# A change to a kernel

A Trainium2 kernel in raw Bass. Each change is traced through the code before it is run; then its result is given, and at the end why.

## The inputs

The reference program's inputs, by name, type and shape:

~~~text
L0_attn_inputs: float32 [8, 512, 256]
L0_attn_W_qkv: float32 [256, 4096]
L0_attn_W_out: float32 [2048, 256]
L0_ffn_alpha: float32 []
L0_ffn_w_gate: float32 [256, 8]
L0_ffn_b_gate: float32 [8]
L0_ffn_W1m: float32 [256, 1024]
L0_ffn_b1m: float32 [1024]
L0_ffn_W2m: float32 [1024, 256]
L0_ffn_b2m: float32 [256]
L0_ffn_W1e: float32 [8, 256, 1024]
L0_ffn_b1e: float32 [8, 1024]
L0_ffn_W2e: float32 [8, 1024, 256]
L0_ffn_b2e: float32 [8, 256]
L1_attn_W_write: float32 [256, 256]
L1_attn_W_read: float32 [256, 256]
L1_attn_decay: float32 [4]
L1_attn_log_alpha: float32 [4]
L1_ffn_g1: float32 [256]
L1_ffn_g2: float32 [256]
L1_ffn_wq: float32 [256, 256]
L1_ffn_wk: float32 [256, 64]
L1_ffn_wv: float32 [256, 64]
L1_ffn_wo: float32 [256, 256]
L1_ffn_gate: float32 [256, 4]
L1_ffn_w1: float32 [4, 256, 768]
L1_ffn_w2: float32 [4, 768, 256]
L1_ffn_w3: float32 [4, 256, 768]
~~~

## The kernel

This version passes the check below. Parts that the changes do not touch are left out, as marked.

~~~python
from contextlib import ExitStack
import concourse.bass as bass
import numpy as np
from concourse import mybir
F32 = mybir.dt.float32
F32R = mybir.dt.float32r
U32 = mybir.dt.uint32
ALU = mybir.AluOpType
ACT = mybir.ActivationFunctionType
AX = mybir.AxisListType
ds = bass.ds
P = 128
B, S, D = 8, 512, 256
KT = D // P
TT = S // P
# ... lines 16 to 18 left out
KVH = 16
HD = 64
def hold(ctx, nc, spent=None):
# ... lines 22 to 25 left out
    def sem(name):
        held = ctx.enter_context(nc.semaphore(name))
        if spent is not None:
            spent.append(held)
        return held
    return sb, ps, sem
def wait_alone(engine, semaphore, value, ticks):
    engine.wait_ge(semaphore, value)
    engine.sem_inc(ticks, 1)
# ... lines 35 to 41 left out
def layernorm_phase(nc, x_dram, ident, xh, xl, xsum, acc, w_gate, b_gate, alpha, row_sb, coef_sb, spent):
    XR = 3
    with ExitStack() as ctx:
        sb, ps, sem = hold(ctx, nc, spent)
# ... lines 46 to 57 left out
        at = sb("gt_at", [B, 8], U32)
# ... lines 59 to 95 left out
        def _(pool):
            pool.memset(ident[:], 0.0).then_inc(id_done, 1)
            pool.wait_ge(id_done, 1)
            pool.affine_select(out=ident[:], in_=ident[:], compare_op=ALU.not_equal, fill=1.0, base=0,
# ... lines 100 to 108 left out
        def _(dve):
# ... lines 110 to 132 left out
            count = [0]
            def link(ins):
                count[0] += 1
                ins.then_inc(chain, 1)
                dve.wait_ge(chain, count[0])
# ... lines 138 to 194 left out
        def _(pe):
            pe.wait_ge(id_done, 2)
            for n in range(B):
# ... lines 198 to 201 left out
                for k in range(KT):
                    for i in range(TT):
                        ins = pe.transpose(xT_ps[n % 3][k][:, P * i:P * i + P], x_in[n % XR][:, i, P * k:P * k + P], ident[:])
# ... lines 205 to 210 left out
def network_phase(nc, x_dram, w1_all, w2_all, b1_all, b2_all, ident, rows, coef, w1_early, w2_early, early_loaded,
                  xh_dram, xl_dram, acc, x1_dram, spent):
    R = B * NF
    with ExitStack() as ctx:
        sb, ps, sem = hold(ctx, nc)
# ... lines 216 to 253 left out
        pool_ticks, sp_ticks = sem("nw_pool_ticks"), sem("nw_sp_ticks")
# ... lines 255 to 258 left out
        def _(sp):
# ... lines 260 to 288 left out
            with sp.Fori(0, B // 2) as pair:
                for bp in range(2):
                    b = pair * 2 + bp
                    for f in range(NF):
                        r = pair * (2 * NF) + (bp * NF + f)
                        par = (NF * bp + f) % 2
                        wait_alone(sp, w_low, r * MT + MT, sp_ticks)
                        load_weights((r + 2) % R, par)
                        wait_alone(sp, gelued, r * MT + 1, sp_ticks)
                        wait_alone(sp, b_sum, r + 1, sp_ticks)
                        load_biases((r + 1) % R, 1 - par)
                        if f == 0:
                            wait_alone(sp, added, b * 2 + 2, sp_ticks)
                            sp.dma_start(x1_view[ds((b + (B - 1)) % B, 1)].rearrange("b p i d -> p (b i) d"), x_nat[:])\
                                .then_inc(stored, 16)
                        if f == 1:
                            wait_alone(sp, stored, b * 16 + 16, sp_ticks)
                            load_nat(b)
                    wait_alone(sp, hid_ready, b * (NF * MT) + NF * MT, sp_ticks)
# ... lines 308 to 316 left out
        def pieces(par, m):
            c = slice(m * P, m * P + P)
# ... lines 319 to 321 left out
        def _(pool):
            def split_high(count, par, m):
                for raw, high, _ in pieces(par, m):
                    ins = pool.tensor_scalar(high, raw, 1.0, 1.0, ALU.mult, ALU.mult)
                ins.then_inc(w_high, 1)
            pool.wait_ge(early_loaded, 32)
            for m in range(LEAD):
                if m == MT // 2:
                    pool.wait_ge(raw_loaded[0], 48)
                raw, high, low = pieces(0, m)[1]
                pool.tensor_scalar(high, raw, 1.0, 1.0, ALU.mult, ALU.mult).then_inc(w2_first, 1)
                if m < LEAD // 2:
                    pool.wait_ge(w2_first, m + 1)
                    pool.tensor_tensor(low, raw, high.bitcast(F32), ALU.subtract).then_inc(w2_rest, 1)
# ... lines 336 to 338 left out
            with pool.Fori(0, B // 2) as pair:
                for bp in range(2):
                    for f in range(NF):
                        r = pair * (2 * NF) + (bp * NF + f)
                        par = (bp * NF + f) % 2
                        for m in range(MT):
                            U = r * MT + m
                            if m == MT - LEAD:
                                wait_alone(pool, raw_loaded[1 - par],
                                           (pair * NF + (bp * NF + f + 1) // 2) * 48 + 48, pool_ticks)
                                wait_alone(pool, unit_done, r * MT + SLOTS, pool_ticks)
                            split_high(U + (LEAD + 1), par if m < MT - LEAD else 1 - par, (m + LEAD) % MT)
        @block.scalar
        def _(act):
# ... lines 353 to 358 left out
            for m in range(LEAD):
                raw, high, _ = pieces(0, m)[0]
                act.activation(high, raw, ACT.Copy).then_inc(w1_first, 1)
            with act.Fori(0, B // 2) as pair:
# ... lines 363 to 384 left out
        def _(dve):
            def first_low(m, which, count):
                dve.wait_ge(count, m + 1)
                raw, high, low = pieces(0, m)[which]
                return dve.tensor_tensor(low, raw, high.bitcast(F32), ALU.subtract)
# ... lines 390 to 394 left out
            def split_low(count, par, m):
                dve.wait_ge(w_high, count)
                for raw, high, low in pieces(par, m):
                    ins = dve.tensor_tensor(low, raw, high.bitcast(F32), ALU.subtract)
                ins.then_inc(w_low, 1)
            def mix(b, b_before):
                dve.wait_ge(gated, b + 1)
                for k in range(KT):
                    ins = dve.tensor_tensor(zT[:, k, :], zT[:, k, :], acc[:, k, ds(b_before * S, S)], ALU.mult)
# ... lines 404 to 415 left out
            with dve.Fori(0, B // 2) as pair:
# ... lines 417 to 451 left out
        def _(pe):
            pe.sem_inc(unit_done, SLOTS)
            def hidden_sums(U, pair, c):
# ... lines 455 to 459 left out
                w = slice(m * P, m * P + P)
# ... lines 461 to 465 left out
            def output_sums(U, c):
# ... lines 467 to 473 left out
                for k in range(KT):
                    w = slice(k * P, k * P + P)
# ... lines 476 to 480 left out
            def turn(b, half):
# ... lines 482 to 485 left out
                for i in range(2):
                    for k in range(KT):
                        at = (2 * half + i) * P
                        ins = pe.transpose(z_ps[:, i * D + k * P:i * D + k * P + P], zT[:, k, at:at + P], ident[:])
# ... lines 490 to 492 left out
            with pe.Fori(0, B // 2) as pair:
# ... lines 494 to 501 left out
def head_attention_phase(nc, w_heads, wo_heads, slopes, ident, xh, xl, acc, xh_dram, xl_dram, row_sb, coef_sb,
                         rows_dram, coef_dram, rows, coef, w1_all, w2_all, w1_early, w2_early, early_loaded, spent):
    with ExitStack() as ctx:
        sb, ps, sem = hold(ctx, nc, spent)
        rel = sb("at_rel", [P, S])
        slope_sb = sb("at_slope", [P, 2 * KVH])
        bias = sb("at_bias", [P, 2, S])
        w_raw = [sb(f"at_w_raw{i}", [P, KT, 256]) for i in range(2)]
        wo_raw = [sb(f"at_wo_raw{i}", [P, D]) for i in range(2)]
        wh, wl = (sb(f"at_w{x}", [P, KT, 256], F32R) for x in "hl")
        woh, wol = (sb(f"at_wo{x}", [P, D], F32R) for x in "hl")
        qst = [sb(f"at_q{i}", [P, 2, S], F32R) for i in range(2)]
        k_twice = [sb(f"at_k_twice{i}", [P, 2, S], F32R) for i in range(2)]
        vT = sb("at_vT", [P, S])
        v = [sb(f"at_v{i}", [P, TT, HD]) for i in range(2)]
# ... lines 517 to 526 left out
        m_ps = [ps(f"at_m_ps{i}") for i in range(3)]
# ... lines 528 to 534 left out
        w_split = sem("at_w_split")
        wo_split = sem("at_wo_split")
        w_chain = sem("at_w_chain")
        scaled = sem("at_scaled")
        proj = sem("at_proj")
        scored = sem("at_scored")
        turned = sem("at_turned")
        summed = sem("at_summed")
        q_high = sem("at_q_high")
        k_high = sem("at_k_high")
        vT_out = sem("at_vT_out")
        exped = sem("at_exped")
        o_high = sem("at_o_high")
        odd_out = sem("at_odd_out")
        even_out = sem("at_even_out")
        biased = sem("at_biased")
        masked = sem("at_masked")
        recips = sem("at_recips")
# ... lines 553 to 558 stand in the diff
            return (j + TT - 1) % TT
        def turned_half(half):
            return t_ps[half][:].rearrange("p (h k q) -> p h k q", h=2, q=HD)
        def turned_at(j):
            qt = block_of(j)
            return slice(qt % 2 if qt < 2 else 0, (qt % 2 if qt < 2 else 0) + qt + 1)
        def score_at(j):
# ... lines 566 to 576 stand in the diff
        @block.sync
        def _(sp):
            sp.dma_start(slope_sb[:], slopes).then_inc(slope_loaded, 16)
            for i in range(2):
                sp.dma_start(w_raw[i][:], w_heads[i]).then_inc(w_loaded[i], 16)
                sp.dma_start(wo_raw[i][:], wo_heads[i]).then_inc(w_loaded[i], 16)
            def copy_k(count, par):
                sp.wait_ge(proj_out, count)
                sp.dma_start(k_twice[par][HD:P, :, :].bitcast(F32), k_twice[par][0:HD, :, :].bitcast(F32))\
                    .then_inc(k_copied[par], 16)
            sp.dma_start(rows_dram, row_sb[:]).then_inc(gate_out, 16)
            sp.dma_start(coef_dram, coef_sb[:]).then_inc(gate_out, 16)
# ... lines 589 to 592 left out
            sp.dma_start(coef[:], coef_dram.rearrange("(a b) f -> a (b f)", a=1).broadcast_to([P, B * NF]))\
                .then_inc(gate_back, 16)
            sp.wait_ge(gate_back, 32)
            row = sp.value_load(rows[0:1, 0:1], min_val=0, max_val=E0)
            sp.dma_start(w1_early[:], w1_all[ds(row, 1)].rearrange("e (k p) h -> p (e k) h", p=P)).then_inc(early_loaded, 16)
            sp.dma_start(w2_early[:], w2_all[ds(row, 1), 0:HID // 2].rearrange("e (m p) d -> p (e m) d", p=P))\
                .then_inc(early_loaded, 16)
            with sp.Fori(0, KVH // 2) as jj:
                for jp in range(2):
                    j = jj * 2 + jp
                    with sp.Fori(0, PAIRS) as pair:
                        for par in range(2):
# ... lines 605 to 611 stand in the diff
                    sp.dma_start(wo_raw[jp][:], wo_heads[ds((j + 2) % KVH, 1)].rearrange("a p n -> p (a n)"))\
                        .then_inc(w_loaded[jp], 16)
            sp.wait_ge(early_loaded, 32)
            sp.wait_ge(spilled, 32 * B)
            for i in range(2):
                sp.wait_ge(w_loaded[i], 32 * (KVH // 2 + 1))
                sp.wait_ge(k_copied[i], 16 * (KVH * B // 2 + 1))
        @block.gpsimd
        def _(pool):
            pool.iota(rel[:], [[-1, S]], base=S - P, channel_multiplier=1,
                      allow_small_or_imprecise_dtypes=True).then_inc(consts, 1)
            pool.wait_ge(consts, 1)
            pool.affine_select(out=rel[:], in_=rel[:], compare_op=ALU.is_ge, fill=BIG, base=S - P,
                               pattern=[[-1, S]], channel_multiplier=1).then_inc(consts, 1)
            def split(hi, lo, raw, n):
                pool.tensor_scalar(hi, raw, 1.0, 1.0, ALU.mult, ALU.mult).then_inc(w_chain, 1)
                pool.wait_ge(w_chain, n + 1)
                return pool.tensor_tensor(lo, raw, hi.bitcast(F32), ALU.subtract)
            def scale(t, j):
                wait_alone(pool, recips, t * TT + (j + 1), pool_ticks)
                for u in (2 * j, 2 * j + 1):
                    p = p_sb[:, u, 0:(block_of(j) + 1) * P]
                    pool.tensor_scalar(p, p, recip[:, u:u + 1], 1.0, ALU.mult, ALU.mult).then_inc(scaled, 1)
            def body(t):
# ... lines 636 to 643 stand in the diff
                for jp in range(2):
                    j = jj * 2 + jp
# ... lines 646 to 659 stand in the diff
        def _(act):
            def take_q(count, par):
                act.wait_ge(proj, count)
                act.activation(qst[par][:, 0, :], m_ps[1 - par][:], ACT.Copy, scale=-HD ** -0.5).then_inc(q_high, 1)
# ... lines 664 to 670 stand in the diff
                act.wait_ge(masked, n * 8 + (u + 3))
                act.activation(p_sb[:, u, 0:N], p_sb[:, u, 0:N], ACT.Exp, bias=nmax[:, u:u + 1],
                               scale=-1.0, accum_out=total[:, u:u + 1]).then_inc(exped, 1)
            def turn_out(n, j, par):
                qt = block_of(j)
                act.wait_ge(turned, n * TT + (3 if j == 1 else j + 1))
                act.activation(pT[par][:, :, 0:qt + 1, qt * P + HD:qt * P + P], turned_half(1)[:, :, turned_at(j), :],
                               ACT.Copy).then_inc(odd_out, 1)
            def take_o(n, par):
                act.wait_ge(summed, n + 1)
# ... lines 681 to 704 stand in the diff
                    turn_out(t, 3, par)
                    for u in range(4, 8):
                        exps(t + 1, u)
            take_o(KVH * B, 1)
        @block.vector
        def _(dve):
            dve.sem_inc(even_out, 1)
            dve.sem_inc(masked, 2)
            for tile in (woh, wol):
                dve.tensor_copy(tile[:], acc[:, 0, 0:D])
            dve.memset(v[1][:], 0.0)
            dve.memset(pT[1][:], 0.0).then_inc(zeroed, 1)
            dve.wait_ge(slope_loaded, 16)
            dve.wait_ge(consts, 2)
            def set_bias(j, first, count):
                for h in range(2):
                    at = h if first else ds((j * 2 + h) % (2 * KVH), 1)
                    slope = slope_sb[:, h:h + 1] if first else slope_sb[:, at]
                    dve.tensor_scalar(bias[:, h, :], rel[:], slope, None, ALU.mult).then_inc(biased, 1)
                dve.wait_ge(biased, count)
            def q_rest(n, par):
                dve.wait_ge(q_high, n + 1)
                dve.scalar_tensor_tensor(out=qst[par][:, 1, :], in0=m_ps[1 - par][:], scalar=-HD ** -0.5,
                                         in1=qst[par][:, 0, :].bitcast(F32), op0=ALU.mult, op1=ALU.subtract)\
                    .then_inc(proj_out, 1)
            def k_rest(n, par):
                dve.wait_ge(k_high, n + 1)
                dve.tensor_tensor(k_twice[par][0:HD, 1, :], m_ps[par][0:HD, :], k_twice[par][0:HD, 0, :].bitcast(F32),
# ... lines 733 to 739 stand in the diff
                wait_alone(dve, scored, n * 8 + (6 if 2 <= u < 6 else u + 1), dve_ticks)
                dve.tensor_tensor_reduce(out=p_sb[:, u, 0:N], in0=s_ps[u % 2][:, score_at(u // 2)],
                                         in1=bias[:, u % 2, S - N:S], scale=1.0, scalar=BIG, op0=ALU.add,
                                         op1=ALU.min, accum_out=nmax[:, u:u + 1]).then_inc(masked, 1)
            def invert(n, j):
                dve.wait_ge(exped, n * 8 + (2 * j + 2))
                dve.reciprocal(recip[:, 2 * j:2 * j + 2], total[:, 2 * j:2 * j + 2]).then_inc(recips, 1)
            def turn_out(n, j, par):
                qt = block_of(j)
                dve.wait_ge(turned, n * TT + (3 if j == 1 else j + 1))
                dve.tensor_copy(pT[par][:, :, 0:qt + 1, qt * P:qt * P + HD], turned_half(0)[:, :, turned_at(j), :])\
                    .then_inc(even_out, 1)
            def add_out(n, par, b, m, skipped=0):
                dve.wait_ge(proj, out_count(n, m) + (-skipped))
                at = acc[:, m, ds(b * S, S)]
                dve.tensor_tensor(at, m_ps[2 if m else par][:], at, ALU.add).then_inc(proj_out, 1)
            def rest_o(n, par):
                dve.wait_ge(o_high, n + 1)
                dve.tensor_tensor(ol[par][:], o_ps[:], oh[par][:].bitcast(F32), ALU.subtract).then_inc(o_low, 1)
            def body(t, par, b_before, new_head=None):
                if new_head is not None:
                    dve.wait_ge(masked, t * 8 + 10)
                    set_bias(new_head, False, new_head * 2 + 2)
                turn_out(t, 0, par)
# ... lines 764 to 786 stand in the diff
            values(3, 0)
            k_rest(1, 1)
            q_rest(1, 1)
            for u in range(2 * TT):
                mask(0, u)
            for j in range(3):
                invert(0, j)
            with dve.Fori(0, KVH) as j:
                with dve.Fori(0, PAIRS - 1) as pair:
                    for par in range(2):
                        body(j * B + pair * 2 + par, par, (pair * 2 + (par + B - 1)) % B)
                body(j * B + (B - 2), 0, B - 3)
# ... lines 799 to 805 stand in the diff
                terms = [(wh, xh), (wl, xh), (wh, xl)]
                for i, (weight, x) in enumerate(terms):
                    for k in range(KT):
                        if i == 2 and k == 0 and last is not None:
                            last()
                        ins = pe.matmul(bank[:], weight[:, k, w:w + P], x[:, k, ds(b * S, S)],
                                        start=(i == 0 and k == 0), stop=(i == 2 and k == KT - 1))
                ins.then_inc(proj, 1)
# ... lines 814 to 833 stand in the diff
            def turnable(n, before, upto):
                pe.wait_ge(even_out, n * TT + (before + 1))
                pe.wait_ge(odd_out, n * TT + (before + 1))
                pe.wait_ge(scaled, n * 8 + 2 * upto)
            def score(n, par, j, late=None):
                u, qt = 2 * j, block_of(j)
                at = slice(qt * P, qt * P + P)
                N = (qt + 1) * P
                if j != 2:
                    pe.wait_ge(masked, n * 8 + (u + 2))
                for i, (q, k) in enumerate([(0, 0), (1, 0), (0, 1)]):
                    if i == 2 and late is not None:
                        late()
                    for h in range(2):
                        rows = slice(HD * h, HD * h + HD)
                        ins = pe.matmul(s_ps[h][:, score_at(j)], qst[par][rows, q, at], k_twice[par][rows, k, 0:N],
                                        start=(i == 0), stop=(i == 2))
                        if i == 2:
                            ins.then_inc(scored, 1)
            def turn(j):
                qt = block_of(j)
                for h in range(2):
                    for k in range(qt + 1):
                        for half in range(2):
                            rows = slice(HD * half, HD * half + HD)
                            ins = pe.transpose(turned_half(half)[:, h, turned_at(j).start + k, :],
                                               p_sb[rows, 2 * j + h, k * P:k * P + P], ident[rows, rows])
                ins.then_inc(turned, 1)
            def weigh(n, par, last=None):
                for k in range(TT):
                    if k == TT - 1 and last is not None:
                        last()
                    for h in range(2):
# ... lines 867 to 910 stand in the diff
            pe.wait_ge(proj_out, 5)
            pe.wait_ge(k_copied[1], 16)
            pe.wait_ge(even_out, 1)
# ... lines 914 to 929 stand in the diff
EPS_RMS = 1.1920928955078125e-07
def recurrence_phase(nc, x1_dram, w_write, w_read, decay, log_alpha, ident, y, r1, s_dram):
    with ExitStack() as ctx:
        sb, ps, sem = hold(ctx, nc)
        x_in = [sb(f"rc_x{i}", [P, TT, D]) for i in range(2)]
        stats = sb("rc_stats", [P, TT, 6])
        mv = sb("rc_mv", [P, TT, 2])
        std = sb("rc_std", [P, 2, TT])
        rstd = sb("rc_rstd", [P, TT])
        squares = sb("rc_squares", [P, TT, D])
        sq_sum = sb("rc_sq_sum", [P, TT])
        eps = sb("rc_eps", [P, 2])
# ... lines 942 to 1143 left out
        def _(pe):
            def turn(n, k):
# ... lines 1146 to 1150 left out
                for i in range(TT):
                    ins = pe.transpose(n_ps[k][:, P * i:P * i + P], y[:, n * TT + i, P * k:P * k + P], ident[:])
# ... lines 1153 to 1161 left out
            def dots(n, g, t):
# ... lines 1163 to 1165 left out
                for h in range(2):
                    rows = slice(HD * h, HD * h + HD)
                    pe.matmul(d_ps[t % 2][h][:, 0:WIDTHS[t]], yT[n % 2][rows, g, P * t:P * t + P],
                              yT[n % 2][rows, g, 1 + P * t:1 + S], start=True, stop=True).then_inc(dotted, 1)
            def reads(n, g, i):
# ... lines 1171 to 1175 left out
                for h in range(2):
                    head = 2 * g + h
                    ins = pe.matmul(r_ps[g][HD * h:HD * h + HD, P * i:S], v[n % 2][:, i, HD * head:HD * head + HD],
# ... lines 1179 to 1243 left out
    m, block, half, h, r = np.ix_(range(2), range(2), range(2), range(4), range(QD // 2))
# ... lines 1245 to 1266 left out
def attention_phase(nc, w_proj, w_out, g1, ropes, spreads, ident, y, r1, recip_dram):
    with ExitStack() as ctx:
        sb, ps, sem = hold(ctx, nc)
# ... lines 1270 to 1300 left out
        m_ps = [ps(f"aa_m_ps{i}") for i in range(2)]
# ... lines 1302 to 1353 left out
        def bank_of(n, name):
            return m_ps[PLACE[n, name] % 2]
        def made_by(n, name):
            return PLACE[n, name] + 1
        def out_by(i):
            return BY_ACT[0:i + 1].count(BY_ACT[i])
# ... lines 1360 to 1428 left out
        def _(pool):
# ... lines 1430 to 1439 left out
            for i in range(2):
                for e in range(2):
                    pool.wait_ge(cleared, 2 * i + e + 1)
                    other = slice(64 - 64 * e, P - 64 * e)
                    pool.tensor_copy(k_all[i][other, e, :, :], pT[0][other, :, 0:S]).then_inc(cleared, 1)
            pool.wait_ge(cleared, 5)
            def turn_k(n):
                pool.wait_ge(dve_out, out_by(PLACE[n, "kk"]))
                low = slice(0, P // 2)
# ... lines 1449 to 1452 left out
            def turn_q(n, m):
                count = 14 * n + 7 * m
                low, high = slice(0, P // 2), slice(P // 2, P)
# ... lines 1456 to 1458 left out
                pool.wait_ge(q_turned, count + 2)
                pool.tensor_tensor(turn1[:, m, :], turn1[:, m, :], turn2[:, m, :], ALU.add).then_inc(q_turned, 1)
                pool.wait_ge(q_turned, count + 3)
                pool.tensor_scalar(q_parts[low, m, 0, :], turn1[low, m, :], 1.0, 1.0, ALU.mult, ALU.mult).then_inc(q_turned, 1)
                pool.tensor_scalar(q_parts[high, m, 1, :], turn1[high, m, :], 1.0, 1.0, ALU.mult, ALU.mult).then_inc(q_turned, 1)
                pool.wait_ge(q_turned, count + 5)
                pool.tensor_tensor(q_parts[high, m, 0, :], turn1[low, m, :], q_parts[low, m, 0, :].bitcast(F32), ALU.subtract)\
                    .then_inc(q_turned, 1)
                pool.wait_ge(q_turned, count + 6)
                pool.tensor_tensor(q_parts[low, m, 1, :], turn1[high, m, :], q_parts[high, m, 1, :].bitcast(F32), ALU.subtract)\
                    .then_inc(q_turned, 1)
                pool.wait_ge(q_turned, count + 7)
# ... lines 1471 to 1478 left out
        def _(act):
# ... lines 1480 to 1487 left out
            def take_k(n, g):
                act.wait_ge(made, made_by(n, f"k{g}"))
                for e in range(2):
                    row = slice(64 * e, 64 * e + M_ROW)
                    ins = act.activation(k_all[n % 2][row, e, g, :], bank_of(n, f"k{g}")[row, :], ACT.Copy)
                ins.then_inc(act_out, 1)
# ... lines 1494 to 1513 left out
            def take(job):
# ... lines 1515 to 1520 left out
                if job and job[1][0] == "k" and job[1] != "kk":
                    take_k(job[0], int(job[1][1]))
# ... lines 1523 to 1541 left out
        def _(dve):
            low, high = slice(0, P // 2), slice(P // 2, P)
# ... lines 1544 to 1548 left out
            def take_k(n):
                dve.wait_ge(made, made_by(n, "kk"))
                bank = bank_of(n, "kk")
                dve.tensor_tensor(turn1[low, 2, :], bank[low, :], rope[low, 2, :], ALU.mult)
                dve.tensor_tensor(turn2[low, 2, :], bank[high, :], rope[high, 2, :], ALU.mult).then_inc(dve_out, 1)
            def take_v(n):
                dve.wait_ge(made, made_by(n, "v"))
                dve.tensor_copy(v[n % 2][:, :, :, 0:QD], bank_of(n, "v")[:, 0:TT * KV1 * QD]
                                .rearrange("p (i g d) -> p i g d", g=KV1, d=QD)).then_inc(dve_out, 1)
# ... lines 1558 to 1571 left out
            def part(G):
# ... lines 1573 to 1591 left out
            def take(job):
# ... lines 1593 to 1595 left out
                if name == "kk":
                    take_k(n)
                if name == "v":
                    take_v(n)
# ... lines 1600 to 1607 left out
            for i in range(2):
                dve.tensor_copy(twice[:, i, :], ident[:]).then_inc(set_up, 1)
            take_k(0)
# ... lines 1611 to 1618 left out
            part(0)
# ... lines 1620 to 1624 left out
            for n in range(B):
                for s in range(STEPS1):
                    G, h = group_of(n, s), s % REP
                    if h == 0 and G + 1 < GROUPS:
                        part(G + 1)
# ... lines 1630 to 1651 left out
        def _(pe):
            def bank_free(n, name):
# ... lines 1654 to 1656 left out
            def turn_x(n, k):
                pe.wait_ge(xr_made, n * TT + TT)
                bank_free(n, f"x{k}")
                for i in range(TT):
                    ins = pe.transpose(bank_of(n, f"x{k}")[:, P * i:P * i + P], xr[:, i, P * k:P * k + P], ident[:])
                ins.then_inc(made, 1)
            def project(n, name):
                if name == "kk":
                    pe.wait_ge(act_out, out_by(PLACE[n, "x1"]))
                bank_free(n, name)
                for k in range(KT):
                    ins = pe.matmul(bank_of(n, name)[:], wp[:, k, PROJ[name]:PROJ[name] + P], xrT[:, k, :],
                                    start=(k == 0), stop=(k == KT - 1))
                ins.then_inc(made, 1)
            def project_v(n):
                bank_free(n, "v")
# ... lines 1673 to 1678 left out
            def spread_k(n, g):
                bank_free(n, f"k{g}")
                pe.wait_ge(k_low, n + 1)
                pe.matmul(bank_of(n, f"k{g}")[:], spread[:, 1, g, :], kk[:], start=True, stop=True).then_inc(made, 1)
            def spread_q(n, i):
                bank_free(n, f"p{i}")
# ... lines 1685 to 1688 left out
            def turn_minus(n, g):
                bank_free(n, f"M{g}")
                pe.wait_ge(parted, 2 * (n * KV1 + g) + 2)
                for i in range(TT):
                    ins = pe.transpose(bank_of(n, f"M{g}")[0:2 * REP, i * P:i * P + P],
                                       minus[:, i].rearrange("p h c -> p (h c)").bitcast(F32), ident[:])
                ins.then_inc(made, 1)
            def project_out(n, half):
                pe.wait_ge(normed, 2 * n + 2)
                bank_free(n, f"out{half}")
                for i in range(2):
                    at = (2 * half + i) * P
                    for pair in range(2):
                        ins = pe.matmul(bank_of(n, f"out{half}")[:, i * D:i * D + D], oT[:, pair, at:at + P], wo[:, pair, :],
                                        start=(pair == 0), stop=(pair == 1))
                ins.then_inc(made, 1)
            def score(G, h, i):
                n, g = divmod(G, KV1)
                head = g * REP + h
                N = (i + 1) * P
                done = (G * REP + h) * TT + i
                if h == 0 and i == 0:
                    pe.wait_ge(act_out, out_by(max(PLACE[n, f"k{g}"], PLACE[n, f"p{2 * g}"])))
                if h == 2 and i == 0:
                    pe.wait_ge(act_out, out_by(PLACE[n, f"p{2 * g + 1}"]))
                if done >= 2:
                    pe.wait_ge(masked, done - 1)
                pe.matmul(a_ps[i % 2][:, 0:N], q_all[n % 2][:, head // 2, N - P:N], k_all[n % 2][:, head % 2, g, 0:N],
                          start=True, stop=True).then_inc(scored, 1)
            def piece(n, s, part):
# ... lines 1719 to 1721 left out
                done = (n * STEPS1 + s) * PIECES + part
                if h == 0 and part == 0:
# ... lines 1724 to 1726 left out
                blocks = (((0, 0),), ((1, P), (3, 0)), ((2, 0),))[part]
# ... lines 1728 to 1733 left out
            def weigh(G, k):
                n, g = divmod(G, KV1)
                if k == 0:
                    pe.wait_ge(exped, REP * PIECES * (G + 1))
                    if G > 0:
                        pe.wait_ge(o_out, G)
                for h in range(REP):
                    ins = pe.matmul(o_ps[VP * h:VP * h + VP, k * P:S], v[n % 2][:, k, g, :],
                                    pT[G % 2][:, h, BLOCK_AT[k]:BLOCK_AT[k] + S - k * P], start=(k == 0), stop=(k == TT - 1))
                if k == TT - 1:
                    ins.then_inc(weighed, 1)
            def side(job):
# ... lines 1746 to 1750 left out
                if name == "kk" or name[0] == "q":
                    project(n, name)
# ... lines 1753 to 1760 left out
                if name[0:3] == "out":
                    project_out(n, int(name[3]))
# ... lines 1763 to 1772 left out
            for h in range(REP):
                for i in range(TT):
                    score(0, h, i)
                for name in (("v",), ("q1",), ("k1",), ("p2", "p3", "M0"))[h]:
                    side((0, name))
            for h in range(REP):
                for i in range(TT):
                    score(1, h, i)
# ... lines 1781 to 1783 left out
            for n in range(B):
                for s in range(STEPS1):
# ... lines 1786 to 1788 left out
                    if ahead:
                        score(G + 2, h, 0)
                    side(side_job(n, s, 0))
                    piece(n, s, 1)
                    if ahead:
                        score(G + 2, h, 1)
                    if h == 1 and G > 0:
                        weigh(G - 1, 1)
                    if h == 2 and G > 0:
                        weigh(G - 1, 2)
                        weigh(G - 1, 3)
                    piece(n, s, 2)
                    if ahead:
                        score(G + 2, h, 2)
                    side(side_job(n, s, 1))
                    if h == 0 and G > 0:
                        weigh(G - 1, 0)
                    if ahead:
                        score(G + 2, h, 3)
            for k in range(TT):
                weigh(GROUPS - 1, k)
            for half in range(2):
                project_out(B - 1, half)
# ... lines 1812 to 1815 left out
CH = 2
NT = B * TT
# ... lines 1818 to 1841 left out
        at = t * TT + i
        pool.indirect_dma_start(xg[:, i, :], None, rows_dram, bass.IndirectOffsetOnAxis(places[:, at:at + 1], 0))\
            .then_inc(got, 16)
def routing_phase(nc, g2, gate, tables, ident, y, w1, w3, w2, w13_raw, w2_raw, w_loaded, owner, places, shares, xg, got,
# ... lines 1846 to 1848 left out
    with ExitStack() as ctx:
        sb, ps, sem = hold(ctx, nc)
# ... lines 1851 to 1874 left out
        part = sb("rt_part", [P, 2, CH, NT])
# ... lines 1876 to 1910 left out
        def _(sp):
# ... lines 1912 to 1917 left out
            for b in range(B):
                at = slice(b * TT, b * TT + TT)
# ... lines 1920 to 1957 left out
        def _(dve):
# ... lines 1959 to 1980 left out
            count = [1]
            def link(ins):
                count[0] += 1
                ins.then_inc(chain, 1)
                dve.wait_ge(chain, count[0])
# ... lines 1986 to 2048 left out
            link(dve.tensor_copy(part[:], part_u[:]))
            def each(column, n):
                return column.rearrange("p (n a) -> p n a", a=1).broadcast_to([P, PER, n])
            tile_of, lane_of = (part[:, i].rearrange("p c t -> p (c t)") for i in range(2))
            share_of = weight[:].rearrange("p c t -> p (c t)")
            for j in range(PARTS):
                at = slice(j * PER, j * PER + PER)
# ... lines 2056 to 2073 left out
        def _(pe):
            def turn(b, par):
                pe.wait_ge(normed, b * TT + TT)
                for k in range(KT):
                    for i in range(TT):
                        ins = pe.transpose(y_ps[par][k][:, P * i:P * i + P], yr[:, b * TT + i, P * k:P * k + P], ident[:])
# ... lines 2080 to 2109 left out
def expert_phase(nc, w1, w3, w2, g2, w13_raw, w2_raw, w_loaded, ident, y, owner, places, shares, xg, got, rows_dram,
                 acc_dram, x1_dram, s_dram, out_dram):
    with ExitStack() as ctx:
        sb, ps, sem = hold(ctx, nc)
# ... lines 2114 to 2152 left out
        def pieces(t, m):
            p, c = t % 2, slice(m * P, m * P + P)
# ... lines 2155 to 2157 left out
        def sides(b):
# ... lines 2159 to 2162 left out
            spare = [raw[:].rearrange("p c k (i d) -> p (c k i) d", d=D)[:, n * TT:n * TT + TT, :]
                     for raw in w13_raw for n in range(3)]
# ... lines 2165 to 2204 left out
        def _(act):
            def split_high(t, m):
# ... lines 2207 to 2210 left out
                for raw, high, _ in pieces(t, m):
                    ins = act.activation(high, raw, ACT.Copy)
# ... lines 2213 to 2251 left out
        def _(dve):
            dve.sem_inc(gated, 2)
            dve.wait_ge(g2_loaded, 16)
            def split_low(t, m):
                dve.wait_ge(w_high, t * M1 + m + 1)
                for raw, high, low in pieces(t, m):
                    ins = dve.tensor_tensor(low, raw, high.bitcast(F32), ALU.subtract)
# ... lines 2259 to 2301 left out
        def _(pe):
            def turn_x(t):
# ... lines 2304 to 2306 left out
                for k in range(KT):
                    for i in range(TT):
                        ins = pe.transpose(x_ps[k][:, P * i:P * i + P], xg[t % XRING][:, i, P * k:P * k + P], ident[:])
                ins.then_inc(turned, 1)
            def hidden_sums(t, m):
# ... lines 2312 to 2316 left out
                for c, bank in ((0, a_ps[m % 2]), (1, b_ps[m % 2])):
                    for i, (w, x) in enumerate([(w13h[p], xh[p]), (w13l[p], xh[p]), (w13h[p], xl[p])]):
                        for k in range(KT):
                            ins = pe.matmul(bank[:], w[:, c, k, m * P:m * P + P], x[:, k, :],
                                            start=(i == 0 and k == 0), stop=(i == 2 and k == KT - 1))
                ins.then_inc(ready, 1)
            def output_sums(t, m):
# ... lines 2324 to 2328 left out
                for i in range(TT):
                    bank = o_ps[i // 2][:, i % 2 * D:i % 2 * D + D]
                    for j, (h, w) in enumerate([(hh, w2h[p]), (hl, w2h[p]), (hh, w2l[p])]):
                        ins = pe.matmul(bank, h[:, m % RING1, i * P:i * P + P], w[:, m, :],
# ... lines 2333 to 2345 left out
def recurrent_kernel(nc, x, w_heads, wo_heads, slopes, w_gate, b_gate, alpha, w1_all, w2_all, b1_all, b2_all, w_write,
# ... lines 2347 to 2356 left out
    with ExitStack() as whole:
        sb, _, _ = hold(whole, nc)
        ident = sb("ident", [P, P])
        spent = []
        with ExitStack() as layer0:
# ... lines 2362 to 2371 left out
            with ExitStack() as mixer:
# ... lines 2373 to 2375 left out
                layernorm_phase(nc, x, ident, xh, xl, xsum, acc, w_gate, b_gate, alpha, row_sb, coef_sb, spent)
                head_attention_phase(nc, w_heads, wo_heads, slopes, ident, xh, xl, acc, xh_dram, xl_dram, row_sb, coef_sb,
                                     rows_dram, coef_dram, rows, coef, w1_all, w2_all, w1_early, w2_early, early_loaded, spent)
            network_phase(nc, x, w1_all, w2_all, b1_all, b2_all, ident, rows, coef, w1_early, w2_early, early_loaded,
                          xh_dram, xl_dram, acc, x1_dram, spent)
        with ExitStack() as layer1:
# ... lines 2382 to 2384 left out
            recurrence_phase(nc, x1_dram, w_write, w_read, decay, log_alpha, ident, y, r1, s_dram)
            attention_phase(nc, w_proj, w_out, g1, ropes, spreads, ident, y, r1, recip_dram)
            with ExitStack() as experts:
# ... lines 2388 to 2396 left out
                routing_phase(nc, g2, gate1, routes, ident, y, w1, w3, w2, w13_raw, w2_raw, w_loaded, owner, places, shares,
                              xg, got, yr_dram, moe_dram)
                expert_phase(nc, w1, w3, w2, g2, w13_raw, w2_raw, w_loaded, ident, y, owner, places, shares, xg, got, yr_dram,
                             moe_dram, x1_dram, s_dram, out)
def lay_out(inputs):
# ... lines 2402 to 2408 left out
    w_qkv, n_q, n_kv = a["L0_attn_W_qkv"], 2 * KVH * HD, KVH * HD
    heads = [w_qkv[:, lo:hi].reshape(KT, P, KVH, -1) for lo, hi in
             ((0, n_q), (n_q, n_q + n_kv), (n_q + n_kv, n_q + 2 * n_kv))]
    slopes = (2.0 ** (-2.0 ** (-(np.log2(2 * KVH) - 3)))) ** np.arange(1, 2 * KVH + 1, dtype=np.float32)
    wq, wk, wv = a["L1_ffn_wq"], a["L1_ffn_wk"], a["L1_ffn_wv"]
    return {
        "x": a["L0_attn_inputs"],
        "w_heads": np.ascontiguousarray(join(heads, 3).transpose(2, 1, 0, 3)),
        "wo_heads": a["L0_attn_W_out"].reshape(KVH, P, D),
# ... lines 2418 to 2453 left out
~~~

## The check

Each version is built for the chip and then run in the instruction-level simulator with its race detector on. The run must end, and the outputs must be finite and agree with the reference within bounds. A version can fail by a data race, a semaphore race, a deadlock, NaN or inf, wrong values, a read of memory that it has not written, or a refusal by the build. The simulator fills memory that was never written with NaN and refuses most reads of bytes that still belong to an earlier tile. The race detector takes semaphore waits and drains, with what follows from them, as order. Queue order serves between TensorE's matmuls and transposes, except in the row-tile case below; on another engine it does not order a compute instruction's write after an earlier compute instruction's read, whatever the distance. It also counts as data races, when nothing orders them, two engines on one PSUM bank and 32-partition quadrant, reads included; two matmuls from different row tiles of one tiling mode into one bank and quadrant; and two Pool instructions in which different Q7 cores both read or both write the same 16 partitions, the cores being counted from each operand's start partition. A wait on an engine's compute instruction covers its earlier compute instructions. Most reads of SBUF or PSUM bytes last written under another tensor's name are refused, padding included.

## Change 1, to the kernel above

~~~diff
--- before.py
+++ after.py
@@ -553,6 +553,7 @@
         proj_out = sem("at_proj_out")
         o_low = sem("at_o_low")
         zeroed = sem("at_zeroed")
+        sp_ticks = sem("at_sp_ticks")
         pool_ticks, dve_ticks, pe_ticks = sem("at_pool_ticks"), sem("at_dve_ticks"), sem("at_pe_ticks")
         block = ctx.enter_context(nc.Block())
         def block_of(j):
@@ -566,11 +567,11 @@
             first = P if block_of(j) == 1 else 0
             return slice(first, first + (block_of(j) + 1) * P)
         def kv_count(n):
-            return n * 5 + (-3)
+            return n * 5 + (-4)
         def q_count(n):
             return n * 5 + (-2)
         def v_count(n):
-            return n * 5 + 1
+            return n * 5 + 2
         def out_count(n, m):
             return n * 5 + (15 - m)
         PAIRS = B // 2
@@ -605,7 +606,7 @@
                             copy_k(kv_count(j * B + pair * 2 + (par + 2)), par)
                     to, half = ((xh_dram, xh), (xl_dram, xl))[jp]
                     sp.dma_start(to[:, :, ds(jj * S, S)], half[:, :, ds(jj * S, S)].bitcast(F32)).then_inc(spilled, 16)
-                    sp.wait_ge(w_split, j + 1)
+                    wait_alone(sp, w_split, 2 * j + 2, sp_ticks)
                     sp.wait_ge(wo_split, j + 1)
                     sp.dma_start(w_raw[jp][:], w_heads[ds((j + 2) % KVH, 1)].rearrange("a p k n -> p (a k) n"))\
                         .then_inc(w_loaded[jp], 16)
@@ -636,8 +637,12 @@
                 scale(t, 3)
                 for j in range(3):
                     scale(t + 1, j)
+            def split_heads(raw, part, n):
+                at = slice(part * P, part * P + P)
+                split(wh[:, :, at], wl[:, :, at], raw[:, :, at], n).then_inc(w_split, 1)
             pool.wait_ge(w_loaded[0], 32)
-            split(wh[:], wl[:], w_raw[0][:], 0).then_inc(w_split, 1)
+            for part in range(2):
+                split_heads(w_raw[0], part, part)
             for j in range(3):
                 scale(0, j)
             with pool.Fori(0, KVH // 2) as jj:
@@ -646,14 +651,15 @@
                     body(j * B)
                     pool.wait_ge(proj, j * (5 * B) + out_count(-1, 0))
                     wait_alone(pool, w_loaded[jp], jj * 32 + 32, pool_ticks)
-                    split(woh[:], wol[:], wo_raw[jp][:], j * 2 + 1).then_inc(wo_split, 1)
-                    body(j * B + 1)
-                    with pool.Fori(1, PAIRS - 1) as pair:
-                        for par in range(2):
-                            body(j * B + pair * 2 + par)
-                    pool.wait_ge(proj, j * (5 * B) + q_count(B - 1))
+                    split(woh[:], wol[:], wo_raw[jp][:], j * 3 + 2).then_inc(wo_split, 1)
+                    with pool.Fori(1, B - 3) as b:
+                        body(j * B + b)
+                    pool.wait_ge(proj, j * (5 * B) + kv_count(B - 1))
                     wait_alone(pool, w_loaded[1 - jp], (jj + jp) * 32 + 32, pool_ticks)
-                    split(wh[:], wl[:], w_raw[1 - jp][:], j * 2 + 2).then_inc(w_split, 1)
+                    split_heads(w_raw[1 - jp], 1, j * 3 + 3)
+                    body(j * B + (B - 3))
+                    wait_alone(pool, proj, j * (5 * B) + q_count(B - 1), pool_ticks)
+                    split_heads(w_raw[1 - jp], 0, j * 3 + 4)
                     body(j * B + (B - 2))
                     body(j * B + (B - 1))
         @block.scalar
@@ -664,7 +670,8 @@
             def take_k(count, par):
                 act.wait_ge(proj, count)
                 act.activation(k_twice[par][0:HD, 0, :], m_ps[par][0:HD, :], ACT.Copy).then_inc(k_high, 1)
-            def take_v(par):
+            def take_v(count, par):
+                act.wait_ge(proj, count)
                 act.activation(vT[HD:P, :], m_ps[par][HD:P, :], ACT.Copy).then_inc(vT_out, 1)
             def exps(n, u):
                 N = (block_of(u // 2) + 1) * P
@@ -681,24 +688,24 @@
                 act.activation(oh[par][:], o_ps[:], ACT.Copy).then_inc(o_high, 1)
             act.sem_inc(odd_out, 1)
             take_k(1, 0)
-            take_v(0)
+            take_v(1, 0)
             take_q(2, 0)
             take_k(4, 1)
-            take_v(1)
+            take_v(4, 1)
             take_q(5, 1)
             for u in range(2 * TT):
                 exps(0, u)
             with act.Fori(0, KVH * B // 2) as pair:
                 for par in range(2):
                     t = pair * 2 + par
+                    take_k(kv_count(t + 2), par)
                     turn_out(t, 0, par)
+                    take_v(v_count(t + 1), par)
                     exps(t + 1, 0)
                     exps(t + 1, 1)
                     take_o(t, 1 - par)
-                    take_k(kv_count(t + 2), par)
                     turn_out(t, 1, par)
                     turn_out(t, 2, par)
-                    take_v(par)
                     exps(t + 1, 2)
                     exps(t + 1, 3)
                     take_q(q_count(t + 2), par)
@@ -733,7 +740,7 @@
                                   ALU.subtract).then_inc(proj_out, 1)
             def values(count, par):
                 dve.wait_ge(proj, count)
-                dve.tensor_copy(v[par][:].rearrange("p i d -> p (i d)"), m_ps[par][:, 0:TT * HD])\
+                dve.tensor_copy(v[par][:].rearrange("p i d -> p (i d)"), m_ps[2][:, 0:TT * HD])\
                     .then_inc(proj_out, 1)
             def mask(n, u):
                 N = (block_of(u // 2) + 1) * P
@@ -764,23 +771,23 @@
                 invert(t, 3)
                 mask(t + 1, 0)
                 mask(t + 1, 1)
+                k_rest(t + 2, par)
                 dve.wait_ge(summed, t + 1)
                 values(v_count(t + 1), 1 - par)
-                rest_o(t, 1 - par)
-                k_rest(t + 2, par)
                 turn_out(t, 1, par)
                 turn_out(t, 2, par)
                 for u in range(2, 6):
                     mask(t + 1, u)
                 invert(t + 1, 0)
+                rest_o(t, 1 - par)
                 turn_out(t, 3, par)
                 q_rest(t + 2, par)
                 mask(t + 1, 6)
                 mask(t + 1, 7)
                 invert(t + 1, 1)
                 invert(t + 1, 2)
-                add_out(t + (-1), 1 - par, b_before, 1)
-                add_out(t + (-1), 1 - par, b_before, 0)
+                add_out(t + (-1), par, b_before, 1)
+                add_out(t + (-1), par, b_before, 0)
             set_bias(0, True, 2)
             k_rest(0, 0)
             q_rest(0, 0)
@@ -799,7 +806,7 @@
                 body(j * B + (B - 1), 1, B - 2, new_head=j + 1)
             rest_o(KVH * B, 1)
             for m in (1, 0):
-                add_out(KVH * B - 1, 1, B - 1, m, skipped=3)
+                add_out(KVH * B - 1, 0, B - 1, m, skipped=2)
         @block.tensor
         def _(pe):
             def project(bank, w, b, last=None):
@@ -814,20 +821,20 @@
             def project_q(n, par, b, last):
                 project(m_ps[1 - par], 0, b, last)
             def project_kv(n, par, b, last):
-                project(m_ps[par], P, b, last)
+                project(m_ps[1 - par], P, b, last)
             def turn_v(n, par):
                 for i in range(TT):
-                    ins = pe.transpose(m_ps[par][:, HD * i:HD * i + HD], vT[HD:P, P * i:P * i + P], ident[HD:P, HD:P])
+                    ins = pe.transpose(m_ps[2][:, HD * i:HD * i + HD], vT[HD:P, P * i:P * i + P], ident[HD:P, HD:P])
                 ins.then_inc(proj, 1)
-            def project_out(n, par, bank_free, last):
+            def project_out(par, o_ready, bank_free, last):
                 for m in (1, 0):
                     bank = m_ps[2 if m else par]
                     if m == 0:
                         bank_free()
                     for i, (w, o) in enumerate([(woh, oh), (wol, oh), (woh, ol)]):
-                        if m == 0 and i == 2:
-                            last()
-                        ins = pe.matmul(bank[:], w[:, m * P:m * P + P], o[par][:], start=(i == 0), stop=(i == 2))
+                        if i == 2:
+                            (o_ready if m else last)()
+                        ins = pe.matmul(bank[:], w[:, m * P:m * P + P], o[1 - par][:], start=(i == 0), stop=(i == 2))
                     ins.then_inc(proj, 1)
             def values_free(n):
                 pe.wait_ge(vT_out, n + 1)
@@ -867,44 +874,44 @@
                         ins = pe.matmul(o_ps[HD * h:HD * h + HD, k * P:S], v[par][:, k, :],
                                         pT[par][:, h, k, k * P:S], start=(k == 0), stop=(k == TT - 1))
                 ins.then_inc(summed, 1)
-            def body(t, half, par, b_next, new_head=None, new_out=None):
-                def pair_turnable():
-                    turnable(t, 1, 3)
-                    pe.wait_ge(proj_out, v_count(t + 1))
-                def next_turnable():
-                    turnable(t, 3, 4)
-                    pe.wait_ge(o_low, t + 1)
+            def body(t, half, par, b, new_keys=None, new_queries=None, new_out=None):
+                def values_turnable():
+                    values_free(t + 1)
+                    pe.wait_ge(proj_out, out_count(t + (-2), 1))
                 def next_unit():
                     turnable(t + 1, 0, 1)
                     pe.wait_ge(k_copied[par], half * 16 + 32)
                 turn(0)
-                score(t + 1, 1 - par, 0, lambda: values_free(t + 1))
+                score(t + 1, 1 - par, 0, values_turnable)
                 turn_v(t + 1, 1 - par)
-                weigh(t + (-1), 1 - par, lambda: pe.wait_ge(proj_out, out_count(t + (-2), 0)))
-                if new_head is not None:
-                    pe.wait_ge(w_split, new_head + 1)
-                project_kv(t + 2, par, b_next, pair_turnable)
+                weigh(t + (-1), 1 - par, lambda: turnable(t, 1, 3))
                 turn(1)
                 turn(2)
                 score(t + 1, 1 - par, 1)
                 score(t + 1, 1 - par, 2)
-                project_q(t + 2, par, b_next, next_turnable)
+                if new_queries is not None:
+                    pe.wait_ge(w_split, new_queries * 2 + 2)
+                project_q(t + 2, par, (b + 2) % B, lambda: turnable(t, 3, 4))
                 turn(3)
                 score(t + 1, 1 - par, 3)
                 if new_out is not None:
                     pe.wait_ge(wo_split, new_out + 1)
-                project_out(t + (-1), 1 - par, lambda: pe.wait_ge(proj_out, q_count(t + 2)), next_unit)
+                project_out(par, lambda: pe.wait_ge(o_low, t + 1), lambda: pe.wait_ge(vT_out, t + 3),
+                            lambda: pe.wait_ge(proj_out, q_count(t + 2)))
+                if new_keys is not None:
+                    pe.wait_ge(w_split, new_keys * 2 + 1)
+                project_kv(t + 3, par, (b + 3) % B, next_unit)
             pe.wait_ge(zeroed, 1)
-            pe.wait_ge(w_split, 1)
+            pe.wait_ge(w_split, 2)
             project(m_ps[0], P, 0)
             project(m_ps[1], 0, 0)
             values_free(0)
-            pe.wait_ge(proj_out, 1)
             turn_v(0, 0)
             pe.wait_ge(proj_out, 2)
             project(m_ps[1], P, 1)
-            pe.wait_ge(proj_out, 3)
             project(m_ps[0], 0, 1)
+            pe.wait_ge(proj_out, 5)
+            project(m_ps[0], P, 2)
             pe.wait_ge(k_copied[0], 16)
             for j in range(TT):
                 score(0, 0, j)
@@ -914,16 +921,12 @@
             pe.wait_ge(odd_out, 1)
             pe.wait_ge(scaled, 2)
             with pe.Fori(0, KVH) as j:
-                body(j * B, j * PAIRS, 0, 2)
-                body(j * B + 1, j * PAIRS, 1, 3, new_out=j)
-                with pe.Fori(1, PAIRS - 1) as pair:
-                    for par in range(2):
-                        body(j * B + pair * 2 + par, j * PAIRS + pair, par, pair * 2 + (par + 2))
-                body(j * B + (B - 2), j * PAIRS + (PAIRS - 1), 0, 0, new_head=j + 1)
-                body(j * B + (B - 1), j * PAIRS + (PAIRS - 1), 1, 1)
+                for b in range(B):
+                    body(j * B + b, j * PAIRS + b // 2, b % 2, b, j + 1 if b == B - 3 else None,
+                         j + 1 if b == B - 2 else None, j if b == 1 else None)
             weigh(KVH * B - 1, 1)
-            pe.wait_ge(o_low, KVH * B + 1)
-            project_out(KVH * B - 1, 1, lambda: (pe.wait_ge(proj_out, 5 * KVH * B + 5), pe.wait_ge(vT_out, KVH * B + 2)), lambda: None)
+            pe.wait_ge(proj_out, 5 * KVH * B + 5)
+            project_out(0, lambda: pe.wait_ge(o_low, KVH * B + 1), lambda: None, lambda: None)
 RH = D // HD
 WIDTHS = [S - P * i for i in range(TT)]
 STARTS = [sum(WIDTHS[:i]) for i in range(TT)]
~~~

### Trace

1. The hunks, in order:
- New semaphore `sp_ticks`.
- `kv_count` becomes 5n-4 and `v_count` 5n+2.
- SP waits for `w_split` >= 2j+2 through `wait_alone`.
- Pool splits `wh`/`wl` in two column halves. `w_chain` arguments become 3j+2, 3j+3 and 3j+4, and the loop over units is regrouped.
- ACT: `take_v` gets its own `proj` wait; `take_k` and `take_v` move to the front of the body.
- DVE: `values` reads `m_ps[2]`; `k_rest` moves before `values`; `rest_o` moves later; `add_out` uses the other parity; the tail uses `skipped=2`.
- PE: `project_kv` writes `m_ps[1 - par]`, is issued last and one unit further ahead; `turn_v` writes `m_ps[2]`; `project_out` takes three callbacks; prologue, loop and tail change.

2. Do the `proj` counts match PE order? Prologue: kv0=1, q0=2, v0=3, kv1=4, q1=5, kv2=6. Body t adds v(t+1)=5t+7, q(t+2)=5t+8, out m1=5t+9, out m0=5t+10, kv(t+3)=5t+11. The functions give `v_count(t+1)`=5t+7, `q_count(t+2)`=5t+8, `out_count(t-1,1)`=5t+9, `out_count(t-1,0)`=5t+10, `kv_count(t+3)`=5t+11. At t=0, 100 and 127 all agree.

3. DVE's `proj_out`: the prologue gives k0=1, q0=2, values=3, k1=4, q1=5. Body t gives k_rest(t+2)=5t+6, values=5t+7, q_rest=5t+8, and the two adds 5t+9 and 5t+10. SP's `copy_k(kv_count(t+2))` waits for 5t+6, exactly the new position of `k_rest`.

4. Bank `m_ps[2]`. `turn_v(t+1)` overwrites out m1 of body t-1, read by the add numbered 5t+4. `values_turnable` waits `out_count(t + (-2), 1)` = 5t+4. Out m1 of body t then overwrites the transposed values. `turnable(t, 3, 4)` needs `even_out` >= 4t+4, which is DVE's `turn_out(t, 2)`, queued after `values`. Closed. In the prologue `turn_v(0)` needs no earlier reader of that bank.

5. Bank `m_ps[1-par]` in body t: does q(t+2) overwrite out m0 of body t-1 before its add (5t+5)? The explicit `proj_out` wait is only 5t+4. However `weigh`'s callback is `turnable(t, 1, 3)`: `even_out` >= 4t+2 is `turn_out(t, 0)`, after both adds of body t-1. That covers it. Later kv(t+3) goes into the same bank; the callback at m == 0 waits `q_count(t + 2)`, and `q_rest` itself follows `take_q` through `q_high`.

6. Bank `m_ps[par]`: out m0 overwrites kv(t+2). Readers are `take_k`, `take_v` and `k_rest`. `bank_free` waits `vT_out` >= t+3, and `take_v` for unit t+2 is number t+3, behind `take_k` on ACT. `k_rest` lies before `turn_out(t, 2)`. During reading, `take_v` uses partitions 64-127 and `k_rest` 0-63: different quadrants, which the Trainium skill's PSUM page allows.

7. Prologue banks. q1 into `m_ps[0]` follows kv0, whose readers are covered by `values_free(0)` and `proj_out` 2. kv1 into `m_ps[1]` follows `q_rest(0)`. kv2 into `m_ps[0]` waits `proj_out` 5, so `q_rest(1)` is over. In body 0, q(2) into `m_ps[1]` follows kv1: `values_free(1)` asks `vT_out` >= 2, and `k_rest(1)` is count 4.

8. `take_k` now starts ACT's body, without `take_o` before it. Can it overwrite `k_twice[par]` while unit t is scored or copied? It waits kv(t+2), issued after all `score(t, ...)`. The Trainium skill's TensorE page says matmuls complete in program order. The copy for unit t was awaited through `k_copied` in earlier `next_unit` calls. At t=0, kv2 precedes the scores and the copy wait, which looks dangerous. Yet ACT first runs `exps(0, 7)`, needing `masked` 10, hence `scored` 8, hence all unit 0 scores after `k_copied[0]` 16. At t=1, kv3 follows `score(1, ..., 3)` and the `k_copied[1]` wait. `k_rest` inherits the order through `k_high`.

9. `vT` is single. `take_v(v_count(t + 1))` waits 5t+7, the transposes of unit t+1, before writing unit t+2. The prologue's `take_v(4, 1)` covers v0=3. `v[1 - par]` still waits `summed` t+1.

10. `project_out` runs four matmuls of m=1 before `o_ready`. Is `oh` ready for i=0? `turnable(t, 3, 4)` requires `odd_out` >= 4t+4, ACT's `turn_out(t, 2)`, after `take_o`. `ol` is read only at i=2 after `o_low` t+1. `o_ps` is rewritten in body t+1, after that same wait. The index `o[1 - par]` is the parity of unit t-1.

11. Weight halves. Keys, columns P to 2P: kv(7) of a head is 40j+31 in body 4, and Pool waits `kv_count(7)`=31 before part 1. The `w_split` value becomes 2j+3; PE at b=5 waits (j+1)*2+1=2j+3, where kv(t+3) first belongs to the next head. Queries: Pool waits 33 (q7 in body 5), raises to 2j+4; PE at b=6 waits 2j+4. `w_chain`: two before the loop, three per head, and n equals the earlier count at each split. Raw buffer jp is reloaded by SP only after 2j+2 and `wo_split` j+1, so both halves and the output weights are read. `2 * j + 2` has its constant on the left of a register expression; the other register products print it on the right, a small builder risk.

12. Deadlock. Pool's bodies before keys are 0 to 4; kv(7) needs `scaled` 8*5+2, done in Pool body 4. q(7) needs `scaled` 48, from `scale(5, 3)` in Pool body 5, before the query wait. The output split waits `proj` 40j+10, made in PE body 0, before any `scale(1, 3)` need. ACT `take_v` needs only PE's v(t+1), which needs `vT_out` t+2 from the prior body. DVE `rest_o` now follows masks 2-5 and `invert(t+1, 0)`; scores 1 and 2 precede `project_out` on PE, and `score(t+1, 3)` needs mask 5 only. `values` needs `weigh(t-1)`, whose callback needs `turn_out(t, 0)`, done. No cycle appears.

13. Tail. After body 127 `proj` is 646; the last outputs make 647 and 648. `add_out` waits 649-2 and 650-2: equal. PE waits `proj_out` 645, the last add of body 127. The m=0 output goes to `m_ps[0]`, over the unused kv130, and `add_out(..., 0, ...)` reads `m_ps[0]`. Operand `o[1]` matches unit 127 and `take_o(..., 1)`.

14. Every count, bank and wait tested agrees. The riskiest access is q(t+2) over the previous out m0, closed by `turnable(t, 1, 3)`. Left-out prologue copies on SP keep their counts 1 and 4. The forecast is a pass, with small residual risk in the unseen lines and the reversed product.

Verdict before the run: it passes the check (chance of passing: 87 in 100).

### Result

The version failed with a data race.

~~~text
RaceCondition: Single-core race (core 0)
WRITE(at_oh1) without proper synchronization with prior op READ(at_oh1) which is PE instruction #12166, but this WRITE is only synchronized with PE instructions through #12164.
Prior Instruction I-3020 :  PE Matmult out=[dt.float32@at_m_ps2_set:[[512, 128], [1, 512]]] in=[dt.float32r@at_oh1_set:[[512, 128], [1, 512]], dt.float32r@at_wol_set+128:[[256, 128], [1, 128]]] start_tensor_calc=False stop_tensor_calc=False tile_size=(128, 128) tile_position=(0, 0) 
Current Instruction I-1256 : ACT Activation wait:S[at_summed]>=129 out=[dt.float32r@at_oh1_set:[[512, 128], [1, 512]]] in=[dt.float32@at_o_ps_set:[[512, 128], [1, 512]], 0, 1, 0] func=ActivationFunctionType.Copy  update:S[at_o_high]++1
~~~

## Trying a fix

The write of `at_oh1` is ACT's final `take_o(KVH * B, 1)`, which waits for `summed` >= 129. The tail's `weigh(KVH * B - 1, 1)` raises that count. PE instruction #12166 comes after it: the matmul of `wol` with `oh` for m=1, i=1 in the tail's `project_out`. The changed `project_out` calls `o_ready` only at i=2, and the tail lost its leading `pe.wait_ge(o_low, KVH * B + 1)`. So i=0 and i=1 may read `oh[1]` before ACT writes unit 127's output. In the loop `turnable(t, 3, 4)` covers these reads, since its `odd_out` 4t+4 follows `take_o`; the tail has no such wait. A repair must order the first two matmuls after `take_o`. A wait for `o_high` 129 in the tail does so and leaves the later `o_low` wait at i=2 in place.

~~~diff
--- before.py
+++ after.py
@@ -927,4 +927,5 @@
             weigh(KVH * B - 1, 1)
             pe.wait_ge(proj_out, 5 * KVH * B + 5)
+            pe.wait_ge(o_high, KVH * B + 1)
             project_out(0, lambda: pe.wait_ge(o_low, KVH * B + 1), lambda: None, lambda: None)
 RH = D // HD
~~~

`take_o` runs 128 times in the loop and once after it, so `o_high` ends at 129 and the new wait covers the last write of `oh[1]`. ACT needs only `summed` 129, which `weigh` has already issued, so no cycle forms. No increment follows the counted ones. The banks and `proj_out` 645 stay as traced. The remaining risk is a second fault in the tail or a later phase that this stop hid. Chance of passing: 91 in 100.

The patched version passed the check.

The run confirms the cause: with the `o_high` wait of 129 the whole check passes, though the patched version was not run on a chip. The patch cures the fault. PE now reads `oh[1]` after ACT has written it. It gives up no part of the change: the first two m=1 matmuls still need not wait for DVE's `rest_o`, and the `o_low` wait stays at i=2. No other printed call needs the same mending.

## Why change 1 failed

An operand written on ACT must be waited for by PE before its first read; the simulator's race detector counts only waits and drains, with what follows from them, as order between engines. Before the change, `o_low` 129 gave that order, because DVE's `rest_o` waits for `o_high`.

A chip could be harmed (not run): the Trainium skill's overview says engines run in parallel and synchronize only through semaphores. Early reads could take unit 125's `oh[1]`, from `take_o(126, 1)`, for unit 127, while the third term uses the new `ol[1]`.

The trace in hindsight. Step 13 went wrong. It said "Operand `o[1]` matches unit 127 and `take_o(..., 1)`", which settles which buffer is meant but not that PE waits for it. Step 10 had asked exactly that question for the loop and closed it with `turnable(t, 3, 4)`. That callback belongs to `project_q`, which the tail does not call. The removed line `pe.wait_ge(o_low, KVH * B + 1)` was in the diff and should have prompted the question of what it had guarded.

Step 10 also says four matmuls run before `o_ready`; there are two, i=0 and i=1. Step 14's statement that every wait tested agrees rests on the gap in step 13. The recounted `proj` and `proj_out` numbers, 646, 647, 648 and 645, stand.

To carry over. When a wait ahead of a helper is moved into a callback inside it, check at each call site, the tail included, which wait covers the operands read before the callback; a cover taken from a neighbouring call in the loop does not exist where that call is absent.
